# Attention stage: per-half reload of the transposed input, and reordered context, maxima and rotary-product work on the Scalar and Vector engines

A Trainium2 kernel in raw Bass, reviewed for correctness before it was run.

## The reference

~~~python
import numpy as np
import jax
import jax.numpy as jnp
def _softmax(x, axis=-1):
    return jax.nn.softmax(x, axis=axis)
def _gelu(x):
    return jax.nn.gelu(x, approximate=True)
def _silu(x):
    return jax.nn.silu(x)
def _sigmoid(x):
    return jax.nn.sigmoid(x)
def _layernorm(x, axis=-1, eps=1e-05):
    m = jnp.mean(x, axis=axis, keepdims=True)
    v = jnp.var(x, axis=axis, keepdims=True)
    return (x - m) / jnp.sqrt(v + eps)
def _scatter_add(tgt, idx, src, axis=0):
    return tgt.at[idx].add(src)
def _segment_sum(src, seg, n):
    return jax.ops.segment_sum(src, seg, n)
kernel_name = 'mk_macaron_d1_jaxref_r8_faab82'
def setup_inputs(seed: int=0):
    np.random.seed(seed)
    _w = jnp.asarray
    def _L0_attn_setup():
        import jax, jax.numpy as jnp
        import numpy as np
        B, S, D = (2, 256, 256)
        H, HD = (16, 128)
        NEG_INF = -1e+30
        def _rope_tables(seq_len, head_dim):
            freqs = 1.0 / 10000.0 ** (np.arange(0, head_dim, 2, dtype=np.float32) / head_dim)
            pos = np.arange(seq_len, dtype=np.float32)
            ang = np.outer(pos, freqs)
            return (jnp.asarray(np.cos(ang)), jnp.asarray(np.sin(ang)))
        def _apply_rope(x, cos, sin):
            x1 = x[..., 0::2]
            x2 = x[..., 1::2]
            rx1 = x1 * cos - x2 * sin
            rx2 = x1 * sin + x2 * cos
            return jnp.stack([rx1, rx2], axis=-1).reshape(x.shape)
        key = jax.random.key(seed)
        ks = jax.random.split(key, 5)
        scale = 1.0 / np.sqrt(D)
        return {'x': jax.random.normal(ks[0], (B, S, D), dtype=jnp.float32), 'Wq': jax.random.normal(ks[1], (D, H * HD), dtype=jnp.float32) * scale, 'Wk': jax.random.normal(ks[2], (D, H * HD), dtype=jnp.float32) * scale, 'Wv': jax.random.normal(ks[3], (D, H * HD), dtype=jnp.float32) * scale, 'Wo': jax.random.normal(ks[4], (H * HD, D), dtype=jnp.float32) * scale}
    _L0_attn_in = _L0_attn_setup()
    def _L0_ffn_setup():
        import jax, jax.numpy as jnp
        import numpy as np
        NUM_EXPERTS = 4
        key = jax.random.key(seed)
        k1, k2, k3 = jax.random.split(key, 3)
        B, N, H = (8, 256, 256)
        E = NUM_EXPERTS
        I = H * 4 // E
        x = jax.random.normal(k1, (B, N, H), dtype=jnp.float32)
        gate_up_proj = jax.random.normal(k2, (E, H, 2 * I), dtype=jnp.float32) * 0.02
        down_proj = jax.random.normal(k3, (E, I, H), dtype=jnp.float32) * 0.02
        return {'x': x, 'gate_up_proj': gate_up_proj, 'down_proj': down_proj}
    _L0_ffn_in = _L0_ffn_setup()
    _d = {'L0_attn_x': _L0_attn_in['x'], 'L0_attn_Wq': _L0_attn_in['Wq'], 'L0_attn_Wk': _L0_attn_in['Wk'], 'L0_attn_Wv': _L0_attn_in['Wv'], 'L0_attn_Wo': _L0_attn_in['Wo'], 'L0_ffn_gate_up_proj': _L0_ffn_in['gate_up_proj'], 'L0_ffn_down_proj': _L0_ffn_in['down_proj']}
    _x0 = _d['L0_attn_x']
    _d['L0_attn_x'] = jax.random.normal(jax.random.fold_in(jax.random.key(seed), 1), (4, 1024, 256), dtype=_x0.dtype)
    del _x0
    return _d
def reference(L0_attn_x, L0_attn_Wq, L0_attn_Wk, L0_attn_Wv, L0_attn_Wo, L0_ffn_gate_up_proj, L0_ffn_down_proj):
    def _L0_attn_ref(x, Wq, Wk, Wv, Wo):
        import jax, jax.numpy as jnp
        import numpy as np
        B, S, D = (2, 256, 256)
        H, HD = (16, 128)
        NEG_INF = -1e+30
        def _rope_tables(seq_len, head_dim):
            freqs = 1.0 / 10000.0 ** (np.arange(0, head_dim, 2, dtype=np.float32) / head_dim)
            pos = np.arange(seq_len, dtype=np.float32)
            ang = np.outer(pos, freqs)
            return (jnp.asarray(np.cos(ang)), jnp.asarray(np.sin(ang)))
        def _apply_rope(x, cos, sin):
            x1 = x[..., 0::2]
            x2 = x[..., 1::2]
            rx1 = x1 * cos - x2 * sin
            rx2 = x1 * sin + x2 * cos
            return jnp.stack([rx1, rx2], axis=-1).reshape(x.shape)
        b, s, _ = x.shape
        cos, sin = _rope_tables(s, HD)
        def split_heads(t):
            return t.reshape(b, s, H, HD).transpose(0, 2, 1, 3)
        q = split_heads(x @ Wq)
        k = split_heads(x @ Wk)
        v = split_heads(x @ Wv)
        q = _apply_rope(q, cos, sin)
        k = _apply_rope(k, cos, sin)
        scale = 1.0 / np.sqrt(HD)
        scores = jnp.einsum('bhqd,bhkd->bhqk', q, k) * scale
        causal = jnp.triu(jnp.ones((s, s), dtype=bool), k=1)
        scores = jnp.where(causal[None, None], NEG_INF, scores)
        attn = jax.nn.softmax(scores, axis=-1)
        ctx = jnp.einsum('bhqk,bhkd->bhqd', attn, v)
        ctx = ctx.transpose(0, 2, 1, 3).reshape(b, s, H * HD)
        return ctx @ Wo
    def _L0_ffn_ref(x, gate_up_proj, down_proj):
        import jax, jax.numpy as jnp
        import numpy as np
        NUM_EXPERTS = 4
        B, N, H = x.shape
        E, _, two_I = gate_up_proj.shape
        I = two_I // 2
        G = N // E
        x4 = x.reshape(B, G, E, H)
        gu = jnp.einsum('bgeh,ehd->bged', x4, gate_up_proj)
        gate, up = (gu[..., :I], gu[..., I:])
        inter = jax.nn.silu(gate) * up
        out = jnp.einsum('bgei,eih->bgeh', inter, down_proj)
        return out.reshape(B, N, H)
    x = L0_attn_x
    x = x + 0.5 * _L0_ffn_ref(_layernorm(x, axis=-1), L0_ffn_gate_up_proj, L0_ffn_down_proj)
    x = x + _L0_attn_ref(_layernorm(x, axis=-1), L0_attn_Wq, L0_attn_Wk, L0_attn_Wv, L0_attn_Wo)
    x = x + 0.5 * _L0_ffn_ref(_layernorm(x, axis=-1), L0_ffn_gate_up_proj, L0_ffn_down_proj)
    return x
_drawn_inputs = setup_inputs
def setup_inputs(seed=0):
    import zlib
    import numpy as np
    out = dict(_drawn_inputs(seed))
    spreads = {}
    factors = {'L0_ffn_gate_up_proj': 3.498, 'L0_ffn_down_proj': 3.497}
    for name, (base, spread) in spreads.items():
        noise = np.random.default_rng([zlib.crc32(name.encode()), seed]).standard_normal(out[name].shape)
        drawn = base * np.exp(spread * noise) if base else spread * noise
        out[name] = jnp.asarray(drawn.astype(out[name].dtype))
    for name, factor in factors.items():
        out[name] = (out[name] * factor).astype(out[name].dtype)
    return out
~~~

## The kernel before

This version passed the check below.

Parts that the change does not touch are left out, as marked.

~~~python
from contextlib import ExitStack
import concourse.bass as bass
import numpy as np
from concourse import mybir
ALU = mybir.AluOpType
ACT = mybir.ActivationFunctionType
AX = mybir.AxisListType
F32 = mybir.dt.float32
F32R = mybir.dt.float32r
P = 128
B, S, D = 4, 1024, 256
H, HD = 16, 128
E, I = 4, 256
EPS = 1e-5
NEG = -1e30
KT = D // P
CH = 512
NCH = S // CH
NT = S // P
PAIRS = H // 2
NPAIR = B * PAIRS
HALF = HD // 2
CTX_LO_DONE_CREDIT = 1
EXP_DONE_CREDIT = 3
INNER_DONE_CREDIT = 2
INNER_LO_CREDIT = 2
OUT_ADDED_CREDIT = 1
OUT_FILLED_CREDIT = 1
P_TURNED_CREDIT = 3
PT_LO_DONE_CREDIT = 2
STORED_CREDIT = 16
XNT_STORED_CREDIT = 32
Y_ADDED_CREDIT = 2
Y_DONE_CREDIT = 2
# ... lines 35 to 38 left out
def ffn_stage(nc, tag, src, dst, gate_up, down, ident, xnt):
    post = xnt is not None
    with ExitStack() as ctx:
        def sb(name, shape, dt=F32):
            return ctx.enter_context(nc.sbuf_tensor(tag + name, shape, dt))
        def ps(name, shape):
            return ctx.enter_context(nc.psum_tensor(tag + name, shape, F32))
        def signal(name):
            return ctx.enter_context(nc.semaphore(tag + name))
# ... lines 48 to 111 left out
        def _(sp):
# ... lines 113 to 117 left out
            for e in range(E):
                sp.dma_start(gu_raw[:, e], gate_up[e].rearrange("(k p) n -> p k n", p=P)).then_inc(w_in[e], 16)
                sp.dma_start(dn_raw[:, e], down[e].rearrange("(k p) n -> p k n", p=P)).then_inc(w_in[e], 16)
            def batch(k, last):
                if not last:
                    sp.wait_ge(res_copied, k + 1)
# ... lines 124 to 128 left out
                if post:
                    sp.wait_ge(turned_lo, groups * k + (8 if last else 12))
                    sp.sem_inc(sp_own, 1)
                    sp.dma_start(xnt[k, 0], f(xo_hi[:, :, :])).then_inc(xnt_stored, 16)
                    sp.dma_start(xnt[k, 1], f(xo_lo[:, :, :])).then_inc(xnt_stored, 16)
            with sp.Fori(0, B - 1) as k:
                batch(k, False)
# ... lines 136 to 140 left out
        def _(pool):
# ... lines 142 to 144 left out
            def root(n, slot):
                pool.wait_ge(var_done, n + 1)
                pool.tensor_tensor(rstd[:, slot], var[:, slot], mhalf[:, :], ALU.pow).then_inc(rstd_done, 1)
            def batch(k, last):
                for e in range(E):
                    pool.wait_ge(inner_hi, E * k + e + 1)
# ... lines 151 to 162 left out
        def _(act):
# ... lines 164 to 167 left out
            def turn_hi(g0, out):
                for g in range(4):
                    act.wait_ge(turned, g0 + g + 1)
                    act.activation(out(g), ps_t[:, g % 2], ACT.Copy).then_inc(turned_hi, 1)
            def batch(k, last):
                def sigmoid(e):
                    act.wait_ge(gu_done, E * k + e + 1)
                    act.wait_ge(inner_done, E * k + e - 1 + INNER_DONE_CREDIT)
                    act.activation(sig[:, e % 2], ps_g[:, e % 2], ACT.Sigmoid).then_inc(sigmoid_done, 1)
                def half(e):
                    act.wait_ge(y_done, E * k + e - 1 + Y_DONE_CREDIT)
                    act.wait_ge(inner_done, E * k + e + 1 + INNER_DONE_CREDIT)
# ... lines 180 to 196 left out
        def _(dve):
# ... lines 198 to 238 left out
            def keep_residual(k):
                dve.tensor_copy(x_res[:, :, :, :], x_in[:, :, :, :]).then_inc(res_copied, 1)
            def batch(k, last):
                silu(k, 0)
                if not last:
# ... lines 244 to 253 left out
                if not last:
                    turn_lo(groups * k + 4, lambda g: xt_part(xt_hi, g), lambda g: xt_part(xt_lo, g))
                add_y(k, 3)
                if not last:
# ... lines 258 to 270 left out
            split_weights(0)
            turn_lo(0, lambda g: xt_part(xt_hi, g), lambda g: xt_part(xt_lo, g))
            for e in range(1, E):
                split_weights(e)
            with dve.Fori(0, B - 1) as k:
                batch(k, False)
            batch(B - 1, True)
        @block.tensor
        def _(pe):
            pe.sem_inc(y_done, Y_DONE_CREDIT)
            def turn_in(n, g0):
                pe.wait_ge(xn_done, 8 * n + 8)
# ... lines 283 to 297 left out
            def gate_up_of(k, e):
                pe.wait_ge(inner_done, E * k + e - 1 + INNER_DONE_CREDIT)
                for out, col in ((ps_g, 0), (ps_u, I)):
                    for m in range(2):
                        n = 0
                        for kt in range(KT):
                            cols = slice(col + P * m, col + P * m + P)
                            x_h = xt_hi[:, kt, e].rearrange("p c q -> p (c q)")
                            x_l = xt_lo[:, kt, e].rearrange("p c q -> p (c q)")
                            for w, x in passes(gu_hi[:, e, kt, cols], gu_lo[:, e, kt, cols], x_h, x_l):
                                last = pe.matmul(out[:, e % 2, D * m:D * m + D], w, x, start=n == 0, stop=n == 3 * KT - 1)
                                n += 1
                last.then_inc(gu_done, 1)
            def down_of(k, e):
# ... lines 312 to 320 left out
                last.then_inc(y_done, 1)
            def batch(k, last):
                pe.wait_ge(turned_lo, groups * k + 4)
                gate_up_of(k, 0)
# ... lines 325 to 338 left out
            with pe.Fori(0, B - 1) as k:
                batch(k, False)
            batch(B - 1, True)
STEPS = 2 * NT
def chunks(s):
    h, i = divmod(s, NT)
    first = 12 * h + (i if i < 4 else 4 + 2 * (i - 4))
    return [(first + c, c, min(CH, P * (i + 1) - CH * c)) for c in range(i // 4 + 1)]
NCHUNK = sum(len(chunks(s)) for s in range(STEPS))
QK_ORDER = [("q", 0), ("q", 1), ("k", 0), ("k", 1), ("q", 2), ("q", 3), ("k", 2), ("k", 3)]
QKV_ORDER = QK_ORDER + [("v", 0), ("v", 1), ("v", 2), ("v", 3)]
QKV_FILLS = dict(zip((0, 2, 3, 4, 6, 7, 8, 10, 11, 12, 14, 15), QKV_ORDER))
OUT_FILLS = {1: 0, 2: 1, 5: 2, 6: 3, 9: 4, 10: 5, 13: 6, 14: 7}
FILLS = []
# ... lines 353 to 357 left out
WEIGHTS = [(1, "v"), (7, "o"), (9, "q"), (12, "k")]
W_INDEX = {w: n for n, (_, w) in enumerate(WEIGHTS)}
W_FIRST = ["q", "k", "v", "q", "k"]
W_BEFORE = len(W_FIRST)
QK_SPLITS = [(0, 0, 1, 0, 0), (1, 0, 1, 1, 0), (3, 0, 1, 0, 1), (6, 0, 1, 1, 1),
             (8, 1, 0, 0, 0), (10, 1, 0, 1, 0), (13, 1, 0, 0, 1), (14, 1, 0, 1, 1)]
QK_BEFORE = 4
RDEN_BEFORE = 1
# ... lines 366 to 369 left out
def attention_stage(nc, src, dst, xnt, wq, wk, wv, wo, rope, mask, ident):
    with ExitStack() as ctx:
        def sb(name, shape, dt=F32):
            return ctx.enter_context(nc.sbuf_tensor(name, shape, dt))
        def ps(name, shape):
            return ctx.enter_context(nc.psum_tensor(name, shape, F32))
        def signal(name):
            return ctx.enter_context(nc.semaphore(name))
        raw = {w: sb(f"raw_{w}", [P, KT, 2 * HD]) for w in "qkvo"}
        w_hi = {w: sb(f"w_hi_{w}", [P, KT, 2 * HD], F32R) for w in "qkvo"}
        w_lo = {w: sb(f"w_lo_{w}", [P, KT, 2 * HD], F32R) for w in "qkvo"}
        xt_hi = sb("xt_hi", [P, KT, S], F32R)
        xt_lo = sb("xt_lo", [P, KT, S], F32R)
        x = sb("x", [P, NT, D])
        cs = sb("cs", [P, 4, 2, 256])
# ... lines 385 to 387 left out
        prod_b = sb("prod_b", [P, 2, 2, 256])
        rot2 = sb("rot2", [P, 2, CH])
        qk_raw = sb("qk_raw", [P, 2, 2, S])
        qk_hi = sb("qk_hi", [P, 2, 2, S], F32R)
# ... lines 392 to 395 left out
        probs = sb("probs", [P, 2, S])
        pt_hi = [sb(f"pt_hi{c}", [P, 4 * (c + 1), CH], F32R) for c in range(2)]
        pt_lo = [sb(f"pt_lo{c}", [P, 4 * (c + 1), CH], F32R) for c in range(2)]
        ctx_hi = sb("ctx_hi", [P, CH], F32R)
        ctx_lo = sb("ctx_lo", [P, CH], F32R)
        part_max = sb("part_max", [P, 2, 4])
        neg_max = sb("neg_max", [P, 4])
        den = sb("den", [P, 2, NT, 2])
        den_sum = sb("den_sum", [P, 2, NT])
        rden = sb("rden", [P, 2, NT])
        ps_s = ps("ps_s", [P, 3, CH])
        ps_t = ps("ps_t", [P, 2, CH])
        ps_c = ps("ps_c", [P, CH])
        ps_f = ps("ps_f", [P, 2, CH])
        const_in = signal("const_in")
        raw_in = {w: signal(f"raw_in_{w}") for w in "qkvo"}
        q_scaled = signal("q_scaled")
        w_hi_done = signal("w_hi_done")
        w_lo_done = signal("w_lo_done")
        xt_in = [signal(f"xt_in{half}") for half in range(2)]
        x_in = [signal(f"x_in{c}") for c in range(2)]
        x_out = [signal(f"x_out{c}") for c in range(2)]
        zeroed = signal("zeroed")
        qk_filled = signal("qk_filled")
        v_filled = signal("v_filled")
        out_filled = signal("out_filled")
        prod_done = signal("prod_done")
# ... lines 423 to 435 left out
        pt_hi_done = signal("pt_hi_done")
        pt_lo_done = signal("pt_lo_done")
        pv_done = signal("pv_done")
        ctx_hi_done = signal("ctx_hi_done")
        ctx_lo_done = signal("ctx_lo_done")
        den_summed = signal("den_summed")
        rden_done = signal("rden_done")
        out_added = signal("out_added")
        sp_own = signal("sp_own")
        dve_own = signal("dve_own")
        def batches(eng, body):
            with eng.Fori(0, B) as b:
                body(b * PAIRS, b, "first")
                with eng.Fori(1, PAIRS - 1) as p:
                    body(b * PAIRS + p, b, "middle")
                body(b * PAIRS + PAIRS - 1, b, "last")
        def weight_view(t, w):
            return t[:, :, :].rearrange("p k (two f) -> p k two f", two=2) if w in "qk" else t[:, :, :]
        def raw_view(w):
            return raw[w][:, :, :].rearrange("p k (f two) -> p k two f", two=2) if w in "qk" else raw[w][:, :, :]
        block = ctx.enter_context(nc.Block())
        @block.sync
        def _(sp):
            w_dram = {"q": wq, "k": wk, "v": wv}
            def load_raw(w, pair):
                if w == "o":
                    view = wo[bass.ds(pair * 2 * HD, 2 * HD), :].rearrange("(h p) d -> p h d", p=P)
                else:
                    view = w_dram[w][:, bass.ds(pair * 2 * HD, 2 * HD)].rearrange("(k p) n -> p k n", p=P)
                sp.dma_start(raw[w][:, :, :], view).then_inc(raw_in[w], 16)
            def load_xt(batch):
                for half in range(2):
                    toks = slice(CH * half, CH * half + CH)
                    sp.dma_start(f(xt_hi[:, :, toks]), xnt[batch, 0][:, :, toks]).then_inc(xt_in[half], 16)
                    sp.dma_start(f(xt_lo[:, :, toks]), xnt[batch, 1][:, :, toks]).then_inc(xt_in[half], 16)
            def shift(m, g):
                sp.wait_ge(rot_done, 8 * m + 2 * g + 2)
                sp.sem_inc(sp_own, 1)
                kind, cols = g % 2, slice(CH * (g // 2), CH * (g // 2) + CH)
                sp.dma_start(qk_raw[HALF:P, kind, 1, cols], qk_raw[HALF:P, kind, 0, cols]).then_inc(parted, 16)
                sp.dma_start(qk_raw[0:HALF, kind, 1, cols], rot2[HALF:P, g % 2]).then_inc(shifted[g], 16)
                sp.wait_ge(parted, 16 * (4 * m + g + 1))
                sp.sem_inc(sp_own, 1)
                sp.dma_start(qk_raw[HALF:P, kind, 0, cols], rot2[0:HALF, g % 2]).then_inc(shifted[g], 16)
            def rows(t, b, c):
                return t[b].rearrange("(t p) d -> p t d", p=P)[:, 4 * c:4 * c + 4]
            def turn_over_x(n, b, c, store):
                sp.wait_ge(out_added, 8 * n + 2 * c + 2 + OUT_ADDED_CREDIT)
                sp.sem_inc(sp_own, 1)
                if store:
                    sp.dma_start(rows(dst, b - 1, c), x[:, 4 * c:4 * c + 4]).then_inc(x_out[c], 16)
                    sp.wait_ge(x_out[c], 16 * b)
                    sp.sem_inc(sp_own, 1)
                sp.dma_start(x[:, 4 * c:4 * c + 4], rows(src, b, c)).then_inc(x_in[c], 16)
            def body(n, b, p, kind, store=True):
                def next_raw(w, at):
                    sp.wait_ge(w_lo_done, W_BEFORE + 4 * n + W_INDEX[w] + 1)
                    sp.sem_inc(sp_own, 1)
                    load_raw(w, (p + at) % PAIRS)
                if kind == "last":
                    sp.wait_ge(v_filled, 4 * n + 4)
                    sp.sem_inc(sp_own, 1)
                    load_xt((b + 1) % B)
                next_raw("v", 2)
                if kind == "first":
                    turn_over_x(n, b, 0, store)
                shift(n + 1, 0)
                if kind == "first":
                    turn_over_x(n, b, 1, store)
                shift(n + 1, 1)
                next_raw("o", 1)
                shift(n + 1, 2)
                next_raw("q", 3)
                shift(n + 1, 3)
                next_raw("k", 3)
            def batch(b, store):
                body(b * PAIRS, b, 0, "first", store)
                with sp.Fori(1, PAIRS - 1) as p:
                    body(b * PAIRS + p, b, p, "middle")
                body(b * PAIRS + PAIRS - 1, b, PAIRS - 1, "last")
            load_xt(0)
            for w in "qkv":
                load_raw(w, 0)
            sp.dma_start(cs[:, :, :, :], rope).then_inc(const_in, 16)
            sp.dma_start(msk[:, :], mask).then_inc(const_in, 16)
            sp.dma_start(idn[:, :], ident).then_inc(const_in, 16)
            load_raw("o", 0)
            for n, w in enumerate(W_FIRST[:3]):
                sp.wait_ge(w_lo_done, n + 1)
                load_raw(w, 1)
            for g in range(4):
                shift(0, g)
            for n, w in enumerate(W_FIRST[3:]):
                sp.wait_ge(w_lo_done, 3 + n + 1)
                load_raw(w, 2)
            batch(0, False)
            with sp.Fori(1, B) as b:
                batch(b, True)
            for c in range(2):
                sp.wait_ge(out_added, 8 * NPAIR + 2 * c + 2 + OUT_ADDED_CREDIT)
                sp.dma_start(rows(dst, B - 1, c), x[:, 4 * c:4 * c + 4]).then_inc(x_out[c], 16)
            for c in range(2):
                sp.wait_ge(x_out[c], 16 * B)
            for w in "qkvo":
                sp.wait_ge(raw_in[w], 16 * (NPAIR + {"q": 3, "k": 3, "v": 2, "o": 1}[w]))
        @block.gpsimd
        def _(pool):
            def weight_lo(w, count, used, n_used):
                pool.wait_ge(w_hi_done, count)
                if used is not None:
                    pool.wait_ge(used, n_used)
                pool.tensor_tensor(weight_view(w_lo[w], w), raw_view(w), weight_view(f(w_hi[w][:, :, :]), w),
                                   ALU.subtract).then_inc(w_lo_done, 1)
            def rotate(m, idx):
                g = idx // 2
                kind, t = "qk".index(QK_ORDER[idx][0]), QK_ORDER[idx][1]
                cols = slice(256 * t, 256 * t + 256)
                pool.wait_ge(prod_done, 8 * m + idx + 1)
                if idx % 2 == 0 and not isinstance(m, int):
# ... lines 555 to 560 left out
                pool.tensor_tensor(rot2[:, g % 2, 256 * (t % 2):256 * (t % 2) + 256], prod_b[:, idx % 2, 0],
                                   prod_b[:, idx % 2, 1], ALU.add).then_inc(rot_done, 1)
            def qk_low(count, h, kind, half):
                toks = slice(CH * half, CH * half + CH)
                pool.wait_ge(qk_hi_done, count)
                pool.tensor_tensor(qk_lo[:, kind, h, toks], qk_raw[:, kind, h, toks], f(qk_hi[:, kind, h, toks]),
                                   ALU.subtract).then_inc(qk_lo_done, 1)
            def v_low(m, h):
                pool.wait_ge(v_hi_done, 2 * m + h + 1)
                cols = slice(HD * h, HD * h + HD)
                pool.tensor_tensor(v_lo[:, :, cols], v_raw[:, :, cols], f(v_hi[:, :, cols]),
                                   ALU.subtract).then_inc(v_lo_done, 1)
            def body(n, b, kind_of_body):
                for s in range(STEPS):
                    for j, (step, _, h, kind, half) in enumerate(QK_SPLITS):
                        if step == s:
                            qk_low(QK_BEFORE + 8 * n + j + 1, h, kind, half)
                    if s in QKV_FILLS and QKV_FILLS[s][0] != "v":
                        rotate(n + 1, QK_ORDER.index(QKV_FILLS[s]))
# ... lines 580 to 583 left out
                    for idx, (step, w) in enumerate(WEIGHTS):
                        if step == s:
                            used, count = {"v": (v_filled, 4 * n + 4), "o": (out_filled, 8 * n + 4 + OUT_FILLED_CREDIT),
                                           "q": (qk_filled, 8 * n + 14), "k": (qk_filled, 8 * n + 16)}[w]
                            weight_lo(w, W_BEFORE + 4 * n + idx + 1, used, count)
# ... lines 589 to 599 left out
        def _(act):
            def v_copy(m, idx):
                act.wait_ge(v_filled, 4 * m + idx + 1)
                act.activation(v_raw[:, 2 * idx:2 * idx + 2].rearrange("p t d -> p (t d)"), ps_f[:, bank("v", idx, m)],
                               ACT.Copy).then_inc(v_raw_done, 1)
            def qk_high(m, h, kind, half, n_scored):
                g = 2 * half + kind
                toks = slice(CH * half, CH * half + CH)
                act.wait_ge(rot_done, 8 * m + 2 * g + 2)
                act.wait_ge(shifted[g], 32 * (m + 1))
                if n_scored is not None:
                    act.wait_ge(scored, n_scored)
                act.activation(qk_hi[:, kind, h, toks], qk_raw[:, kind, h, toks], ACT.Copy).then_inc(qk_hi_done, 1)
            def v_high(m, h, sig, n):
                act.wait_ge(v_raw_done, 4 * m + 4)
                act.wait_ge(sig, n)
                cols = slice(HD * h, HD * h + HD)
                act.activation(v_hi[:, :, cols], v_raw[:, :, cols], ACT.Copy).then_inc(v_hi_done, 1)
            def exps(n, s, slot_used=True):
                act.wait_ge(max_done, STEPS * n + s + 1)
                if slot_used:
                    before = chunks(s - 2)[-1][0] if s >= 2 else chunks(s - 2 + STEPS)[-1][0] - NCHUNK
                    act.wait_ge(p_turned, NCHUNK * n + before + 1 + P_TURNED_CREDIT)
                h, i = divmod(s, NT)
                for ci, c, k in chunks(s):
                    act.activation(probs[:, s % 2, CH * c:CH * c + k], ps_s[:, ci % 3, 0:k], ACT.Exp,
                                   bias=neg_max[:, s % 4:s % 4 + 1],
                                   accum_out=den[:, h, i, c:c + 1]).then_inc(exp_done, 1)
            def pt_high(n, s, ci, c, k):
                i = s % NT
                act.wait_ge(p_turned, NCHUNK * n + ci + 1 + P_TURNED_CREDIT)
                act.activation(pt_hi[i // 4][:, 4 * c:4 * c + k // P, P * (i % 4):P * (i % 4) + P],
                               ps_t[:, ci % 2, 0:k].rearrange("p (j q) -> p j q", q=P), ACT.Copy).then_inc(pt_hi_done, 1)
            def ctx_high(n, k):
                act.wait_ge(pv_done, 4 * n + k + 1)
                act.wait_ge(out_filled, 8 * n + 2 * k + 2 + OUT_FILLED_CREDIT)
                act.activation(ctx_hi[:, :], ps_c[:, :], ACT.Copy).then_inc(ctx_hi_done, 1)
            def body(n, b, kind_of_body):
                for s in range(STEPS):
                    if s in QKV_FILLS and QKV_FILLS[s][0] == "v":
                        if QKV_FILLS[s][1] == 0:
                            act.wait_ge(v_lo_done, 2 * n + 2)
                        v_copy(n + 1, QKV_FILLS[s][1])
                    m, nxt = (n, s + 1) if s + 1 < STEPS else (n + 1, 0)
                    if len(chunks(nxt)) == 1:
                        exps(m, nxt)
                    for ci, c, k in chunks(s):
                        pt_high(n, s, ci, c, k)
                    if len(chunks(nxt)) > 1:
                        exps(m, nxt)
                    if s % 4 == 3:
                        ctx_high(n, s // 4)
                    for step, w in WEIGHTS:
                        if step == s:
                            if w == "q":
                                act.wait_ge(q_scaled, n + 3)
                            else:
                                act.wait_ge(raw_in[w], 16 * n + {"v": 32, "o": 16, "k": 48}[w])
                            used, count = {"v": (v_filled, 4 * n + 4), "o": (out_filled, 8 * n + 4 + OUT_FILLED_CREDIT),
                                           "q": (qk_filled, 8 * n + 14), "k": (qk_filled, 8 * n + 16)}[w]
                            act.wait_ge(used, count)
                            act.activation(weight_view(w_hi[w], w), raw_view(w), ACT.Copy).then_inc(w_hi_done, 1)
                    for step, ahead, h, kind, half in QK_SPLITS:
                        if step == s:
                            qk_high(n + ahead, h, kind, half, NCHUNK * n + (NCHUNK // 2 if ahead else 1))
                    if s == 2:
                        v_high(n, 0, p_turned, NCHUNK * n + 1 + P_TURNED_CREDIT)
                    if s == 5:
                        v_high(n, 1, pv_done, 4 * n + 1)
            act.sem_inc(exp_done, EXP_DONE_CREDIT)
            for n, w in enumerate(W_FIRST):
                if n == 3:
                    for idx in range(4):
                        v_copy(0, idx)
                    for j in range(4):
                        qk_high(0, 0, j % 2, j // 2, None)
                    act.wait_ge(qk_filled, 8)
                if w == "q":
                    act.wait_ge(q_scaled, 1 + n // 3)
                else:
                    act.wait_ge(raw_in[w], 16 + 16 * (n // 3))
                act.activation(weight_view(w_hi[w], w), raw_view(w), ACT.Copy).then_inc(w_hi_done, 1)
            exps(0, 0, False)
            batches(act, body)
            ctx_high(NPAIR, 0)
        @block.vector
        def _(dve):
# ... lines 687 to 700 left out
            for s in range(STEPS):
                i = s % NT
                parts.append(parts[-1] + (1 if i == 0 else 2 if i <= 4 else 3))
            def part_maxima(n, s, which):
                i = s % NT
                ci, c, k = chunks(s)[which]
                at = which
                dve.wait_ge(scored, NCHUNK * n + ci + 1)
                if c == i // 4:
                    dve.sem_inc(dve_own, 1)
                    own = ps_s[:, ci % 3, k - P:k]
                    dve.tensor_tensor_reduce(own, own, msk[:, :], 1.0, -3e38, ALU.add, ALU.max,
# ... lines 713 to 719 left out
                if c == i // 4:
                    dve.wait_ge(part_done, (parts[STEPS] * n if not isinstance(n, int) else 0) + parts[s] + at)
                    dve.tensor_reduce(neg_max[:, s % 4:s % 4 + 1], part_max[:, s % 2, 0:at], AX.X, ALU.max,
                                      negate=True).then_inc(max_done, 1)
            def pt_low(n, s, ci, c, k):
                i = s % NT
                at = (slice(4 * c, 4 * c + k // P), slice(P * (i % 4), P * (i % 4) + P))
                dve.wait_ge(pt_hi_done, NCHUNK * n + ci + 1)
                dve.tensor_tensor(pt_lo[i // 4][:, at[0], at[1]], ps_t[:, ci % 2, 0:k].rearrange("p (j q) -> p j q", q=P),
                                  f(pt_hi[i // 4][:, at[0], at[1]]), ALU.subtract).then_inc(pt_lo_done, 1)
            def ctx_low(n, k):
                dve.wait_ge(ctx_hi_done, 4 * n + k + 1)
                dve.tensor_tensor(ctx_lo[:, :], ps_c[:, :], f(ctx_hi[:, :]), ALU.subtract).then_inc(ctx_lo_done, 1)
            def reciprocal(n, r):
                h, c = divmod(r, 2)
                blocks = slice(4 * c, 4 * c + 4)
                dve.wait_ge(exp_done, NCHUNK * n + chunks(NT * h + 4 * c + 3)[-1][0] + 1 + EXP_DONE_CREDIT)
                if c:
                    dve.tensor_tensor(den_sum[:, h, blocks], den[:, h, blocks, 0], den[:, h, blocks, 1],
                                      ALU.add).then_inc(den_summed, 1)
                    dve.wait_ge(den_summed, 2 * n + h + 1)
                    dve.reciprocal(rden[:, h, blocks], den_sum[:, h, blocks]).then_inc(rden_done, 1)
                else:
                    dve.reciprocal(rden[:, h, blocks], den[:, h, blocks, 0]).then_inc(rden_done, 1)
            def add_out(n, w, kind):
                h = 1 if w < 4 else 0
                dve.wait_ge(out_filled, 8 * n + w + 1 + OUT_FILLED_CREDIT)
                for u in range(2):
                    t = 4 * (w // 2 % 2) + 2 * (w % 2) + u
                    last = dve.scalar_tensor_tensor(out=x[:, t], in0=ps_f[:, bank("o", w, n), D * u:D * u + D],
                                                    scalar=rden[:, h, t:t + 1], in1=x[:, t], op0=ALU.mult, op1=ALU.add)
                last.then_inc(out_added, 1)
            def body(n, b, kind_of_body):
                for s in range(STEPS):
                    m, nxt = (n, s + 1) if s + 1 < STEPS else (n + 1, 0)
                    if s == 7:
                        scale_q(n + 2)
                    part_maxima(m, nxt, 0)
                    if s in QKV_FILLS and QKV_FILLS[s][0] != "v":
                        products(n + 1, QK_ORDER.index(QKV_FILLS[s]))
                    work = chunks(s)
                    pt_low(n, s, *work[0])
                    if len(chunks(nxt)) > 1:
                        part_maxima(m, nxt, 1)
                    if len(work) > 1:
                        pt_low(n, s, *work[1])
                    if s in OUT_FILLS:
                        w = OUT_FILLS[s]
                        if w % 2 == 0:
                            dve.wait_ge(rden_done, 4 * n + w // 2 - 1 + RDEN_BEFORE)
                        if kind_of_body == "first" and w in (4, 6):
                            dve.wait_ge(x_in[w // 2 - 2], 16 * b + 16)
                        add_out(n, w, kind_of_body)
                    if s in (4, 8, 12, 15):
                        reciprocal(n, {4: 0, 8: 1, 12: 2, 15: 3}[s])
                    if s % 4 == 3:
                        ctx_low(n, s // 4)
            for t in (pt_lo[1][:, :, :], v_hi[:, :, HD:], ctx_hi[:, :], ctx_lo[:, :], w_hi["o"][:, :, :], w_lo["o"][:, :, :]):
                dve.memset(f(t), 0.0).then_inc(zeroed, 1)
            dve.memset(x[:, :, :], 0.0).then_inc(zeroed, 1)
            dve.memset(rden[:, :, :], 0.0).then_inc(rden_done, RDEN_BEFORE)
            dve.sem_inc(pt_lo_done, PT_LO_DONE_CREDIT)
            dve.sem_inc(ctx_lo_done, CTX_LO_DONE_CREDIT)
            dve.sem_inc(out_added, OUT_ADDED_CREDIT)
            scale_q(0)
            dve.wait_ge(const_in, 48)
            for idx in range(8):
                products(0, idx)
            scale_q(1)
            part_maxima(0, 0, 0)
            batches(dve, body)
            add_out(NPAIR, 0, None)
            add_out(NPAIR, 1, None)
            ctx_low(NPAIR, 0)
            add_out(NPAIR, 2, None)
            add_out(NPAIR, 3, None)
        @block.tensor
        def _(pe):
            def bank_free(n, kind, idx):
                at = FILLS.index((kind, idx)) - 2
                before, j = FILLS[at]
                back = 1 if at < 0 else 0
                if before == "o":
                    pe.wait_ge(out_added, 8 * (n - back) + j + 1 + OUT_ADDED_CREDIT)
                elif before == "v":
                    pe.wait_ge(v_raw_done, 4 * (n + 1 - back) + j + 1)
                else:
                    pe.wait_ge(prod_done, 8 * (n + 1 - back) + QK_ORDER.index((before, j)) + 1)
            def fill(m, kind, idx):
                out = ps_f[:, bank(kind, idx, m)]
                if kind == "v":
                    for u in range(2):
                        t = 2 * idx + u
                        n = 0
                        for kt in range(KT):
                            cols = slice(P * t, P * t + P)
                            for a, w in passes(xt_hi[:, kt, cols], xt_lo[:, kt, cols], w_hi["v"][:, kt], w_lo["v"][:, kt]):
                                last = pe.matmul(out[:, 256 * u:256 * u + 256], a, w, start=n == 0, stop=n == 5)
                                n += 1
                    last.then_inc(v_filled, 1)
                    return
                for two in range(2):
                    n = 0
                    for kt in range(KT):
                        cols, toks = slice(P * two, P * two + P), slice(256 * idx, 256 * idx + 256)
                        for w, a in passes(w_hi[kind][:, kt, cols], w_lo[kind][:, kt, cols], xt_hi[:, kt, toks], xt_lo[:, kt, toks]):
                            last = pe.matmul(out[:, 256 * two:256 * two + 256], w, a, start=n == 0, stop=n == 5)
                            n += 1
                last.then_inc(qk_filled, 1)
            def fill_out(w):
                h = 1 if w < 4 else 0
                for u in range(2):
                    cols = slice(P * (2 * (w % 2) + u), P * (2 * (w % 2) + u) + P)
                    n = 0
                    for a, ww in passes(ctx_hi[:, cols], ctx_lo[:, cols], w_hi["o"][:, h], w_lo["o"][:, h]):
# ... lines 835 to 837 left out
            def scores(n, s, which):
                h, i = divmod(s, NT)
                ci, c, k = chunks(s)[which]
                pe.wait_ge(exp_done, NCHUNK * n + ci - 2 + EXP_DONE_CREDIT)
                j = 0
                for q, kk in passes(qk_hi[:, 0, h, P * i:P * i + P], qk_lo[:, 0, h, P * i:P * i + P],
                                    qk_hi[:, 1, h, CH * c:CH * c + k], qk_lo[:, 1, h, CH * c:CH * c + k]):
                    last = pe.matmul(ps_s[:, ci % 3, 0:k], q, kk, start=j == 0, stop=j == 2)
                    j += 1
                last.then_inc(scored, 1)
            def turn(n, s, which):
                ci, c, k = chunks(s)[which]
                pe.wait_ge(exp_done, NCHUNK * n + ci + 1 + EXP_DONE_CREDIT)
                pe.wait_ge(pt_lo_done, NCHUNK * n + ci - 1 + PT_LO_DONE_CREDIT)
                for j in range(k // P):
                    last = pe.transpose(ps_t[:, ci % 2, P * j:P * j + P], probs[:, s % 2, CH * c + P * j:CH * c + P * j + P], idn[:, :])
                last.then_inc(p_turned, 1)
            def context(h, c, blocks):
# ... lines 856 to 876 left out
            def body(n, b, kind_of_body):
                for s in range(STEPS):
                    h, i = divmod(s, NT)
                    m, nxt = (n, s + 1) if s + 1 < STEPS else (n + 1, 0)
                    if s == 3:
                        pe.wait_ge(qk_lo_done, QK_BEFORE + 8 * n)
                    if s in (7, 11):
                        pe.wait_ge(qk_lo_done, QK_BEFORE + 8 * n + (2 if s == 7 else 4))
                    if s == STEPS - 1:
                        pe.wait_ge(qk_lo_done, QK_BEFORE + 8 * n + 6)
                    scores(m, nxt, 0)
                    if s in QKV_FILLS:
                        kind, idx = QKV_FILLS[s]
                        if kind == "q" and idx in (0, 2) and kind_of_body == "last":
                            pe.wait_ge(xt_in[idx // 2], 32 * b + 64)
                        if idx == 0:
                            pe.wait_ge(w_lo_done, {"q": 4 * n + 4, "k": 4 * n + 5, "v": W_BEFORE + 4 * n + 1}[kind])
# ... lines 894 to 897 left out
                    turn(n, s, 0)
                    if len(chunks(nxt)) > 1:
                        scores(m, nxt, 1)
                    if s in OUT_FILLS:
                        w = OUT_FILLS[s]
# ... lines 903 to 907 left out
                        fill_out(w)
                    if len(chunks(s)) > 1:
                        turn(n, s, 1)
                    if i % 4 == 0:
                        add_context(n, h, i)
            pe.sem_inc(out_filled, OUT_FILLED_CREDIT)
            pe.sem_inc(p_turned, P_TURNED_CREDIT)
            for half in range(2):
                pe.wait_ge(xt_in[half], 32)
            order = QKV_ORDER
            for at, (kind, idx) in enumerate(order):
# ... lines 919 to 954 left out
_INS = ['L0_attn_x', 'L0_attn_Wq', 'L0_attn_Wk', 'L0_attn_Wv', 'L0_attn_Wo', 'L0_ffn_gate_up_proj', 'L0_ffn_down_proj']
def macaron(nc, x, wq, wk, wv, wo, gate_up, down, rope, mask, ident, out):
    x1 = nc.dram_tensor("x1", [B, S, D], F32).ap()
    x2 = nc.dram_tensor("x2", [B, S, D], F32).ap()
    xnt = nc.dram_tensor("xnt", [B, 2, P, KT * S], F32).ap().rearrange("b h p (k t) -> b h p k t", k=KT)
    ffn_stage(nc, "ffn1_", x, x1, gate_up, down, ident, xnt)
    attention_stage(nc, x1, x2, xnt, wq, wk, wv, wo, rope, mask, ident)
    ffn_stage(nc, "ffn2_", x2, out, gate_up, down, ident, None)
def kernel(**inputs):
# ... lines 964 to 969 left out
    for name, value in [(name, inputs[name]) for name in _INS] + list(constants().items()):
        a = _np.ascontiguousarray(value)
        arrays[f"in_{name}_dram"] = a
        args.append(nc.dram_tensor(f"in_{name}_dram", a.shape, _mybir.dt.from_np(a.dtype), kind="ExternalInput").ap())
    args.append(nc.dram_tensor("out_0_dram", (B, S, D), F32, kind="ExternalOutput").ap())
# ... lines 975 to 978 left out
~~~

## The change

The change shortens the waits in the attention loop. The transposed input of the next batch is now loaded one token half at a time, each half as soon as the V projections that read it are finished, instead of both halves after the fourth V fill. At the steps where the next score row has two chunks, ScalarE rounds the finished context before the next exponentials, and VectorE computes the low part right after its first probability residue. The rotary products move behind the second partial maximum, so that the softmax chain is served first.

~~~diff
--- before.py
+++ after.py
@@ -462,13 +462,12 @@
                     view = wo[bass.ds(pair * 2 * HD, 2 * HD), :].rearrange("(h p) d -> p h d", p=P)
                 else:
                     view = w_dram[w][:, bass.ds(pair * 2 * HD, 2 * HD)].rearrange("(k p) n -> p k n", p=P)
                 sp.dma_start(raw[w][:, :, :], view).then_inc(raw_in[w], 16)
-            def load_xt(batch):
-                for half in range(2):
-                    toks = slice(CH * half, CH * half + CH)
-                    sp.dma_start(f(xt_hi[:, :, toks]), xnt[batch, 0][:, :, toks]).then_inc(xt_in[half], 16)
-                    sp.dma_start(f(xt_lo[:, :, toks]), xnt[batch, 1][:, :, toks]).then_inc(xt_in[half], 16)
+            def load_xt(batch, half):
+                toks = slice(CH * half, CH * half + CH)
+                sp.dma_start(f(xt_hi[:, :, toks]), xnt[batch, 0][:, :, toks]).then_inc(xt_in[half], 16)
+                sp.dma_start(f(xt_lo[:, :, toks]), xnt[batch, 1][:, :, toks]).then_inc(xt_in[half], 16)
             def shift(m, g):
                 sp.wait_ge(rot_done, 8 * m + 2 * g + 2)
                 sp.sem_inc(sp_own, 1)
                 kind, cols = g % 2, slice(CH * (g // 2), CH * (g // 2) + CH)
@@ -492,11 +491,12 @@
                     sp.wait_ge(w_lo_done, W_BEFORE + 4 * n + W_INDEX[w] + 1)
                     sp.sem_inc(sp_own, 1)
                     load_raw(w, (p + at) % PAIRS)
                 if kind == "last":
-                    sp.wait_ge(v_filled, 4 * n + 4)
-                    sp.sem_inc(sp_own, 1)
-                    load_xt((b + 1) % B)
+                    for half in range(2):
+                        sp.wait_ge(v_filled, 4 * n + 2 * half + 2)
+                        sp.sem_inc(sp_own, 1)
+                        load_xt((b + 1) % B, half)
                 next_raw("v", 2)
                 if kind == "first":
                     turn_over_x(n, b, 0, store)
                 shift(n + 1, 0)
@@ -512,9 +512,10 @@
                 body(b * PAIRS, b, 0, "first", store)
                 with sp.Fori(1, PAIRS - 1) as p:
                     body(b * PAIRS + p, b, p, "middle")
                 body(b * PAIRS + PAIRS - 1, b, PAIRS - 1, "last")
-            load_xt(0)
+            for half in range(2):
+                load_xt(0, half)
             for w in "qkv":
                 load_raw(w, 0)
             sp.dma_start(cs[:, :, :, :], rope).then_inc(const_in, 16)
             sp.dma_start(msk[:, :], mask).then_inc(const_in, 16)
@@ -644,12 +645,12 @@
                     if len(chunks(nxt)) == 1:
                         exps(m, nxt)
                     for ci, c, k in chunks(s):
                         pt_high(n, s, ci, c, k)
+                    if s % 4 == 3:
+                        ctx_high(n, s // 4)
                     if len(chunks(nxt)) > 1:
                         exps(m, nxt)
-                    if s % 4 == 3:
-                        ctx_high(n, s // 4)
                     for step, w in WEIGHTS:
                         if step == s:
                             if w == "q":
                                 act.wait_ge(q_scaled, n + 3)
@@ -754,14 +755,16 @@
                     m, nxt = (n, s + 1) if s + 1 < STEPS else (n + 1, 0)
                     if s == 7:
                         scale_q(n + 2)
                     part_maxima(m, nxt, 0)
+                    work = chunks(s)
+                    pt_low(n, s, *work[0])
+                    if s % 8 == 3:
+                        ctx_low(n, s // 4)
+                    if len(chunks(nxt)) > 1:
+                        part_maxima(m, nxt, 1)
                     if s in QKV_FILLS and QKV_FILLS[s][0] != "v":
                         products(n + 1, QK_ORDER.index(QKV_FILLS[s]))
-                    work = chunks(s)
-                    pt_low(n, s, *work[0])
-                    if len(chunks(nxt)) > 1:
-                        part_maxima(m, nxt, 1)
                     if len(work) > 1:
                         pt_low(n, s, *work[1])
                     if s in OUT_FILLS:
                         w = OUT_FILLS[s]
@@ -771,9 +774,9 @@
                             dve.wait_ge(x_in[w // 2 - 2], 16 * b + 16)
                         add_out(n, w, kind_of_body)
                     if s in (4, 8, 12, 15):
                         reciprocal(n, {4: 0, 8: 1, 12: 2, 15: 3}[s])
-                    if s % 4 == 3:
+                    if s % 8 == 7:
                         ctx_low(n, s // 4)
             for t in (pt_lo[1][:, :, :], v_hi[:, :, HD:], ctx_hi[:, :], ctx_lo[:, :], w_hi["o"][:, :, :], w_lo["o"][:, :, :]):
                 dve.memset(f(t), 0.0).then_inc(zeroed, 1)
             dve.memset(x[:, :, :], 0.0).then_inc(zeroed, 1)
~~~

## The check

The check is the build for the chip, then a run in the instruction-level simulator with its race detector on. The run must end, and the outputs must be finite and agree with the reference within bounds. The ways it can end:

A. it passes
B. a data race: two accesses to the same memory (SBUF, PSUM or DRAM) that nothing orders, a PSUM bank conflict among them
C. a semaphore race: a wait that different increments can meet, or an increment or clear that is not ordered with a wait and can change what the wait sees
D. deadlock or hang: instructions wait on each other for ever, whether the build finds the cycle, the simulator stops, or the run times out
E. NaN or inf turns up in an output or on the way
F. wrong values: finite, but they differ from the reference by more than the check allows
G. a read of memory that was never written or still holds another tile's data, or an access out of bounds
H. the build refuses the kernel: no space, an operand or instruction that the hardware rules do not allow, or a check of the builder such as low-precision accumulation
I. the chip stops the program with an error

## The review, before the run

**xt_hi / xt_lo reload (SP writes, PE reads).** `fill` reads `P * t` with `t = 2 * idx + u` for V, so v0 and v1 touch tokens 0–511 and v2 and v3 touch 512–1023. For Q and K, `256 * idx` puts idx 0,1 in half 0 and idx 2,3 in half 1.

- `QKV_FILLS` places q0,q1,k0,k1 at steps 0,2,3,4, q2,q3,k2,k3 at 6,7,8,10, and v0..v3 at 11,12,14,15.
- Pair n's V fills bring `v_filled` to 4n+1..4n+4. `4 * n + 2 * half + 2` is therefore 4n+2 after v1, the last reader of half 0, and 4n+4 after v3, the last reader of half 1.
- Earlier Q/K readers precede these on PE, whose matmuls finish in order.
- The next reader of half 0 is q0 at step 0 of the last body, behind `pe.wait_ge(xt_in[idx // 2], 32 * b + 64)`. q2 does the same for half 1. The initial load gives 32 and each reload adds 32, so the counts hold for b = 0..3.
- v2/v3 may run while half 0 is being written, on disjoint columns. The old version already let PE read half 0 while half 1 could be in flight.
- `sp_own` gains one increment per batch; nothing in the SP block, which is shown whole, waits on it.

**ACT reorder.** Only s=3 and s=11 change, because nxt=8 and nxt=16 have one chunk.

- `ctx_high(n, 0)` needs `pv_done` 4n+1 and `out_filled` 8n+3. The latter is the credit plus 8n+2 fills, so w=1 at PE step 2.
- The `pt_high` just before it waited for `turn` of step 3, which PE issues after both. `add_context` runs before `turn` at step 3.
- At s=11 it needs the context finished at step 11 and w=5 at step 10, again before `turn(11)`. ACT cannot block here on anything that needs the delayed `exps`.
- The write to `ctx_hi` stays behind the fills that read the old value.

**DVE reorder.** ctx_low runs at 3, 11 (`s % 8 == 3`) and 7, 15 (`s % 8 == 7`): four per body in the same order, so `ctx_lo_done` counts are unchanged.

- Possible cycle at s=3: `ctx_low` now precedes `part_maxima(n, 4, 1)`, which feeds `max_done` for `exps(n, 4)`. ACT now does `ctx_high` before those exps, so there is no cycle. Had only the DVE side moved, it would have deadlocked.
- `ctx_low` still follows `pt_low(3)`, so `ctx_lo_done` still implies the residue is written. ps_c stays ordered as PE, ACT, DVE, PE.

**Products later.** `pt_low(s, 0)` needs PE `turn(s, 0)`, which follows the fill of step s. That fill waits through `bank_free` for the consumer two fills back. With fills listed in step order, that is k0 on q1 (step 2), o2 on k0 (3), q2 on k1 (4), q3 on q2 (6), k3 on k2 (8), v0 on k3 (10). Each consumer is in an earlier step, so products of step s are never needed by the work now ahead of them. `scores(nxt, 1)` needs only the exponentials of chunk ci-3, also issued earlier.

**Lost implicit orders.** `max_done`, `pt_lo_done` and the early `ctx_lo_done` no longer imply that step's products.

- The visible users of products wait by name: Pool on `prod_done`, PE on `prod_done` in `bank_free`, ACT and SP on `rot_done`.
- `exp_done` is waited for explicitly by scores, turn and reciprocal.
- `add_out` still follows products within its step.

**Other buffers.** ps_s and ps_t keep their producer-consumer chains. neg_max[s % 4] is rewritten only after `scored`, which implies exps of step s-4. den, rden, probs and pt_hi keep their waits.

**Shapes, initialisation, numerics.** DMA shapes, dtypes and arithmetic are the same. The zeroed buffers and credits that cover n=0 are untouched.

**Least trusted:** the bodies of `products` and `add_context`, which are not shown. An unstated reliance on the old DVE order could sit there. Slot reuse against Pool is not made weaker by running products later.

Chances: A 93, B 3, C 1, D 2, E 0.2, F 0.3, G 0.2, H 0.2, I 0.1.

Forecast: A.

## The result

The version passed the check.

## Why

**Reload of xt by halves.** Pair n's V fills take `v_filled` to 4n+1 through 4n+4.

- v0 and v1 read tokens 0–511, because `t = 2 * idx + u` and each block is `P * t`. v2 and v3 read 512–1023.
- The wait `sp.wait_ge(v_filled, 4 * n + 2 * half + 2)` therefore passes at 4n+2, after the last reader of half 0, and at 4n+4, after the last reader of half 1.
- The Q and K fills that read the same halves come earlier in PE's order.
- The new data is first read behind `pe.wait_ge(xt_in[idx // 2], 32 * b + 64)`. The first load gives 32 and each of the b+1 reloads adds 32, so the wait asks for the full total of both DMAs on that semaphore.
- While half 0 is written, v2 and v3 read other columns.

A threshold one lower for half 0 (4n+1) would not by itself have covered v1, which reads tokens 256–511. That variant was not run.

**The context moved on both engines.** The place of the context work changes at s=3 and s=11 only, since steps 8 and 16 have one chunk.

- On DVE, `ctx_low` now stands before `part_maxima(m, nxt, 1)`, whose end raises `max_done`.
- On ACT, `ctx_high` now stands before the `exps(m, nxt)` that wait for that `max_done`.
- ACT's own needs at s=3 are `pv_done` 4n+1, from the context finished at step 3, and `out_filled` 8n+3, from fill w=1 at step 2. Both lie before `turn(n, 3, 0)` on PE, which the preceding `pt_high` already awaits.

With the DVE move alone, ACT's code order would be `exps` and then `ctx_high`, and DVE's order `ctx_low` and then `part_maxima`. DVE would wait in `ctx_low` for `ctx_high`, and ACT would wait in `exps` for `part_maxima`: a deadlock. That variant was not run.

**Counts and residues.** `s % 8 == 3` and `s % 8 == 7` still give four `ctx_low` calls a body, in the same order. Steps 3 and 11 have one chunk, so every `pt_low` of the step precedes the moved call, and `ctx_lo_done` still stands for the residue too. Steps 7 and 15 have a second `pt_low`, and there the call stays at the end.

**Products later.** They now stand behind the first `pt_low` in every step that has products, behind the second partial maximum at steps 3, 4 and 6, and behind `ctx_low` at step 3, whose needs are listed above. Two consumers matter.

- `bank_free` looks two fills back. With fills in step order, every product it needs belongs to an earlier step.
- In the rotary chain, `qk_high` for the next pair stands at steps 8, 10, 13 and 14 and needs products of steps up to 2, 4, 7 and 10.

So nothing ahead of a step's products on DVE waits for those products. The arithmetic is unchanged.

**Not settled.** The bodies of `products`, `add_context` and `bank`, parts of `rotate` and `part_maxima`, the construction of `FILLS`, and the waits before `fill_out` are left out. That they add no hidden reliance on the old order is inferred from the pass. The runs shown compare whole versions, so none isolates a single move, and no timing gain is shown.

## On a chip

No chip run is shown, so actual overlap and speed stay open. For the two DMAs that share `xt_in[half]`, the wait asks for the sum of both full increments; by the Trainium skill's page on DMA bandwidth and descriptors only a full count means the data has landed. The next reload on that semaphore waits for V fills that stand behind this wait on PE, so early engine completions cannot satisfy it.

## The review in hindsight

The review forecast A and was right. The step that decided it was testing the two context moves together: "ACT now does `ctx_high` before those exps, so there is no cycle", with the counterfactual that the DVE move alone would deadlock. The count of `v_filled` against the token halves closed the other risk.

One gap is real. The later products were tested for blocking through `bank_free` and `scores` only. The consumers through `rot_done` were named as ordered, but their steps were not counted. `QK_SPLITS` with `ahead` = 1 shows the next pair's `qk_high` at steps 8, 10, 13 and 14, after the products each needs (steps up to 2, 4, 7 and 10), so the conclusion stands.

The list of bank dependences also omits q1 on q0 and o4 on q3; both point to an earlier step.

## What to carry to other kernels

When work moves earlier on one in-order engine, list what it waits for and check that the producer's engine does not first wait for something the move has pushed later; two matching moves can be safe where one alone would close a cycle. When a bulk reload is split into parts, set each part's threshold from the last reader of that part, with the slice indices worked out. When DMAs share a semaphore, wait for the sum of their full increments, and check that no later DMA on it can start before those increments have landed.
